# A change to a kernel

A Trainium2 kernel in raw Bass. Each change is traced through the code before it is run; then its result is given, and at the end why.

## The inputs

The reference program's inputs, by name, type and shape:

~~~text
x: float32 [8, 128, 512]
itok_B_3_7: int32 [8]
itok_Bx16_0_63: int32 [8, 16]
itok_B_207_1644: int32 [8]
L0_cond_weight: float32 [8, 512, 512]
L0_attn_wq: float32 [512, 512]
L0_attn_wk: float32 [512, 128]
L0_attn_wv: float32 [512, 128]
L0_attn_wo: float32 [512, 512]
L0_cond2_Wq: float32 [4096, 512]
L0_cond2_Wk: float32 [1024, 512]
L0_cond2_Wv: float32 [1024, 512]
L0_cond2_Wo: float32 [512, 4096]
L0_cond2_q_norm_w: float32 [128]
L0_cond2_k_norm_w: float32 [128]
L0_cond2_k_cache: float32 [64, 32, 8, 128]
L0_cond2_v_cache: float32 [64, 32, 8, 128]
L0_ffn_gate: float32 [8, 16]
L0_ffn_kernel: float32 [512, 512]
L0_ffn_bias: float32 [512]
L0_ffn_lora_A: float32 [16, 32, 512]
L0_ffn_lora_B: float32 [16, 512, 32]
L0_ffn_lora_A_shared: float32 [32, 512]
L0_ffn_lora_B_shared: float32 [512, 32]
~~~

## The kernel

This version passes the check below. Parts that the changes do not touch are left out, as marked.

~~~python
from contextlib import ExitStack
import numpy as np
import concourse.bass as bass
from concourse import mybir
F32 = mybir.dt.float32
R32 = mybir.dt.float32r
BF16 = mybir.dt.bfloat16
I32 = mybir.dt.int32
ALU = mybir.AluOpType
ACT = mybir.ActivationFunctionType
AX = mybir.AxisListType
P = 128
B = 8
D = 512
C = D // P
H1, KV1, HD1 = 32, 8, 16
R1 = H1 // KV1
QKV1 = (H1 + 2 * KV1) * HD1
SCALE1 = HD1 ** -0.5
STEPS = B * KV1
# ... lines 21 to 32 left out
PR1 = KV1 // 2
QCOLS = H1 * HD1
# ... lines 35 to 43 left out
def build_program(nc, I, out):
    ctx = ExitStack()
    with ctx:
# ... lines 47 to 56 left out
        pair = [ctx.enter_context(nc.psum_tensor(f"pair{i}", [P, 2, 512], F32)) for i in range(2)]
        b0, b1, b2, b3 = (pair[0][:, 0, :], pair[0][:, 1, :], pair[1][:, 0, :], pair[1][:, 1, :])
        b4, b5, b6, b7 = (t[:, :] for t in bank)
        xT_h = sb("xT_h", [P, C, B * P], R32)
        xT_l = sb("xT_l", [P, C, B * P], R32)
# ... lines 62 to 69 left out
        lw_raw = s1("lw_raw", [P, C, D])
        lw_h, lw_l = s1("lw_h", [P, C, D], R32), s1("lw_l", [P, C, D], R32)
# ... lines 72 to 74 left out
        wo_raw = sb("wo_raw", [P, R1, D], F32, raw)
# ... lines 76 to 86 left out
        xr = s1("xr", [P, C, P])
        tok_sb = s1("tok_sb", [P, D])
        k_sb = s1("k_sb", [P, KV1 * HD1])
# ... lines 90 to 93 left out
        vp = [s1(f"vp{k}", [P, KV1, 2 * HD1]) for k in range(3)]
        nm1 = [s1(f"nm1_{k}", [P, 4]) for k in range(3)]
        sum1 = [s1(f"sum1_{k}", [P, R1, KV1]) for k in range(2)]
# ... lines 97 to 161 left out
        def ev(name):
            if name not in sem_of:
                sem_of[name] = sem(name)
            return sem_of[name]
        def since(e, name, n):
            if n >= 1:
                e.wait_ge(ev(name), n)
        def f32(ap):
            return ap.bitcast(F32)
        def flat(ap):
            return ap.rearrange("p a b -> p (a b)")
        def token_cols(b):
# ... lines 174 to 180 stand in the diff
        def transposed1(e, n):
            e.wait_ge(ev("dv_t1"), n + 1 - steps_evicted_by_act(n + 1))
            since(e, "ac_t1", steps_evicted_by_act(n + 1))
        def phase1_done(e):
            e.wait_ge(ev("dv_x1T"), B)
            e.wait_ge(ev("ac_x1T"), B)
            e.wait_ge(ev("st_x1"), 16 * B)
# ... lines 188 to 196 left out
        def sync_program(e):
            lora_regs = [e.alloc_register(f"lora_id{k}") for k in range(B)]
            page_regs = [e.alloc_register(f"page{k}") for k in range(PAGES_ROW)]
            def load_ids():
                e.dma_start(ids[:, :], I["lora_ids"]).then_inc(ev("ld_ids"), 16)
            def load_x_t(b):
                since(e, "x_split", b)
                e.dma_start(xr[:, :, :], I["x_t"][:, :, token_cols(b)]).then_inc(ev("ld_xr"), 16)
            def load_lora_weight(b):
                if b == 0:
                    e.wait_ge(ev("ld_ids"), 16)
                    e.load(lora_regs, ids[0:1, :])
                if b == 1:
                    e.wait_ge(ev("dv_lw0"), C)
                since(e, "lw_split", b - 1)
                w = e.snap(lora_regs[b], min_val=0, max_val=7)
                if b == 0:
                    for c in range(C):
                        e.dma_start(lw_raw[:, c, :], I["lora_w"][bass.ds(w, 1), :, c, :].rearrange("a p n -> (a p) n"))\
                            .then_inc(ev(f"ld_lw0_{c}"), 16)
                else:
                    e.dma_start(lw_raw[:, :, :], I["lora_w"][bass.ds(w, 1), :, :, :].rearrange("a p c n -> (a p) c n"))\
                        .then_inc(ev("ld_lw"), 16)
            def load_weights1():
                for c in range(C):
                    e.dma_start(w_raw[:, c, :], I["w_qkv1"][:, c, :]).then_inc(ev(f"ld_wa_{c}"), 16)
            def load_lora_factor(m):
                since(e, "pe_leff", m - 1)
                src, half = I[("lora_a", "lora_b")[m // 2]], m % 2
                e.dma_start(la[m % 2], src[:, LH * half:LH * (half + 1)]).then_inc(ev(f"ld_la{m % 2}"), 16)
            def load_gate():
                e.wait_ge(ev("dv_gate0"), 1)
                for j in range(GJ):
                    e.dma_start(gate_bd[N_LORA * j:N_LORA * (j + 1), B * j:B * (j + 1)],
                                I["gate_t"]).then_inc(ev("ld_gate"), 16)
            def store_lora_factor(m):
                dst, half = (aeff_dram, beff_dram)[m // 2], m % 2
                e.wait_ge(ev("dv_leff"), m + 1)
                for k in range(2):
                    e.dma_start(dst.rearrange("j b n -> (j b) n")[:, LH * half + 512 * k:LH * half + 512 * (k + 1)],
                                leff[64 * k:64 * (k + 1), :]).then_inc(ev("st_leff"), 16)
            def store_table(n):
                e.wait_ge(ev("po_tabn"), 2 * (n + 1))
                e.dma_start(tabs_dram[:, :, HD2 * n:HD2 * (n + 1)].rearrange("b p d -> p b d"),
                            tab).then_inc(ev("st_tab"), 16)
            def store_x1(b):
                e.wait_ge(ev("dv_x1"), b + 1)
                e.dma_start(x1_dram[b, :, :], x1[:, :]).then_inc(ev("st_x1"), 16)
            def load_x(b):
                since(e, "dv_x1", b - 1)
                e.dma_start(x_in[b % 2][:, :], I["x"][b, :, :]).then_inc(ev(f"ld_x{b % 2}"), 16)
            def store_kT(b):
                since(e, f"ld_qk{b % 2}", 192 * (b // 2))
                e.wait_ge(ev("dv_kT"), b + 1)
                for part, src in enumerate((qkT_h, qkT_l)):
                    e.dma_start(qk_dram[b % 2, part, :, QCOLS:], f32(src[:, QCOLS:])).then_inc(ev("st_kT"), 16)
            def load_kT(b):
                e.wait_ge(ev("st_kT"), 32 * (b + 1))
                e.wait_ge(ev("dv_zero"), 4)
                since(e, "pe_s1", 8 * (b - 1))
                for half in range(2):
                    for n, part in enumerate((0, 1, 0)):
                        row = 64 * half + HD1 * n
                        src = qk_dram[b % 2, part, :, QCOLS:].rearrange("(r a d) t -> a d r t", a=2, d=HD1)
                        e.dma_start(f32(kbd[b % 2][row:row + HD1, :, half, :]), src[half, :, :, :])\
                            .then_inc(ev(f"ld_qk{b % 2}"), 16)
            def store_qT(b, part):
                e.wait_ge(ev(("ac_qT", "dv_qT")[part]), b + 1)
                e.dma_start(qk_dram[b % 2, part, :, 0:QCOLS], f32((qkT_h, qkT_l)[part][:, 0:QCOLS]))\
                    .then_inc(ev(f"st_qT{part}"), 16)
            def load_qT(b, part):
                e.wait_ge(ev(f"st_qT{part}"), 16 * (b + 1))
                for half in range(2):
                    for n in ((0, 1), (2,))[part]:
                        row = 64 * half + HD1 * n
                        src = qk_dram[b % 2, part, :, 0:QCOLS].rearrange("(a r d) n -> a d r n", a=2, d=HD1)
                        e.dma_start(f32(qst[b % 2][row:row + HD1, :, :]), src[half, :, :, :])\
                            .then_inc(ev(f"ld_qk{b % 2}"), 16)
            def load_cache(i):
# ... lines 276 to 290 left out
                for k in range(PAGES_ROW):
                    page = e.snap(page_regs[k], min_val=0, max_val=PAGES - 1)
                    j, c = k % (P // PAGE), k // (P // PAGE)
                    e.dma_start(kv[i % 2][PAGE * j:PAGE * (j + 1), c, :],
                                I["kv_cache"][g, bass.ds(page, 1), :, :].rearrange("a p n -> (a p) n"))\
                        .then_inc(ev(f"ld_kv{i % 2}"), 16)
            def load_weight(g, c, kind):
# ... lines 298 to 301 left out
                e.dma_start((wst, wost)[kind][:, :], (I["w_qkv2"], I["w_o2"])[kind][g, :, c, :])\
                    .then_inc(ev(f"ld_wg{kind}"), 16)
            def load_ffn():
# ... lines 305 to 314 left out
                e.dma_start(a_sh[:, :, :], I["a_shared"]).then_inc(ev("ld_f"), 16)
            def load_ffn_kernel(c):
                since(e, "po_kern", c)
                e.dma_start(kst[:, :], I["ffn_kernel"][:, c, :]).then_inc(ev("ld_kern"), 16)
            def load_ffn_b():
# ... lines 320 to 325 left out
                for b in range(B):
                    e.dma_start(b_eff[RANK:2 * RANK, b, :], I["b_shared"]).then_inc(ev("ld_b"), 16)
                    e.dma_start(b_eff[2 * RANK:2 * RANK + 1, b, :], I["bias"]).then_inc(ev("ld_b"), 16)
            def load_x1(b):
                if b == 0:
                    e.wait_ge(ev("dv_k_rope"), 2 * GROUPS)
                since(e, "dv_y", b - 1)
                e.dma_start(x1_in[b % 2][:, :], x1_dram[b, :, :]).then_inc(ev(f"ld_x1_{b % 2}"), 16)
            def store_y(b):
                e.wait_ge(ev("dv_y"), b + 1)
                e.dma_start(out[b, :, :], y[b % 2][:, :]).then_inc(ev(f"st_y{b % 2}"), 16)
            load_ids()
# ... lines 338 to 355 stand in the diff
            e.dma_start(inv_freq[:, :], I["inv_freq"].partition_broadcast(P)).then_inc(ev("ld_small"), 16)
            e.dma_start(qw[:, :], I["q_norm_w"].partition_broadcast(P)).then_inc(ev("ld_small"), 16)
# ... lines 358 to 388 stand in the diff
                if n == STEPS - 5:
                    load_cache(0)
            phase1_done(e)
            load_cache(1)
            for i in range(GROUPS):
                if i + 2 < GROUPS:
                    load_cache(i + 2)
# ... lines 396 to 415 left out
        def pool_program(e):
# ... lines 417 to 435 left out
            def split_wo1():
                e.wait_ge(ev("ld_wo"), 16)
                e.tensor_copy(wo_h[:, :, :], wo_raw[:, :, :]).then_inc(ev("po_wo1"), 1)
                e.wait_ge(ev("po_wo1"), 1)
                e.tensor_tensor(wo_l[:, :, :], wo_raw[:, :, :], f32(wo_h[:, :, :]), ALU.subtract)\
                    .then_inc(ev("po_wo1"), 1)
            def split_lora_weight(b):
                cols = token_cols(b)
                e.wait_ge(ev("dv_lw"), b)
                since(e, "pe_cond", b)
                e.tensor_tensor(lw_l[:, :, :], lw_raw[:, :, :], f32(lw_h[:, :, :]), ALU.subtract)\
                    .then_inc(ev("lw_split"), 1)
                e.wait_ge(ev("dv_xh"), b + 1)
                e.tensor_tensor(xT_l[:, :, cols], xr[:, :, :], f32(xT_h[:, :, cols]), ALU.subtract)\
                    .then_inc(ev("x_split"), 1)
            def inverse_rows(b):
                e.wait_ge(ev("dv_inv1"), b + 1)
                since(e, "dv_on", b)
                e.tensor_copy(inv_rows[:, :, :], inv1[:, :, :].broadcast_to([P, H1, HD1])).then_inc(ev("po_inv"), 1)
            def oT_low(b):
                e.wait_ge(ev("ac_oT"), b + 1)
                since(e, "pe_wo1", b)
                e.tensor_tensor(oT_l[:, :], on[:, :], f32(oT_h[:, :]), ALU.subtract).then_inc(ev("po_oT"), 1)
            def masks():
                e.wait_ge(ev("ld_small"), 64)
                e.wait_ge(ev("po_iota"), 2)
                link(e.tensor_copy(lens[:, :], lens_i[:, :]), "tab")
                link(e.tensor_scalar(out=pos[:, :], in0=lens[:, :], scalar1=tok_no[:, 0:1], scalar2=None,
                                     op0=ALU.add), "tab")
                for b in range(B):
                    e.tensor_scalar(out=key_mask[:, b, 0:CACHED], in0=key_no, scalar1=lens[:, b:b + 1],
                                    scalar2=MASKED, op0=ALU.is_ge, op1=ALU.mult).then_inc(ev("po_mask"), 1)
            def angles():
                link(e.tensor_tensor(ang, pos[:, :].unsqueeze(2).broadcast_to([P, B, HALF]),
                                     inv_freq[:, :].unsqueeze(1).broadcast_to([P, B, HALF]), ALU.mult), "tab")
                link(e.tensor_scalar(out=turns, in0=ang, scalar1=float(1 / (2 * np.pi)),
                                     scalar2=MAGIC_ROUND, op0=ALU.mult, op1=ALU.add), "tab")
                link(e.tensor_scalar(out=turns, in0=turns, scalar1=-MAGIC_ROUND, scalar2=None, op0=ALU.add), "tab")
                for part in TWO_PI_PARTS:
                    link(e.tensor_scalar(out=cos, in0=turns, scalar1=-part, scalar2=None, op0=ALU.mult), "tab")
                    link(e.tensor_tensor(ang, ang, cos, ALU.add), "tab")
                e.tensor_scalar(out=ang, in0=ang, scalar1=PI_SAFE, scalar2=-PI_SAFE,
                                op0=ALU.min, op1=ALU.max).then_inc(ev("po_ang"), 1)
            def table(n):
# ... lines 480 to 487 left out
                for half in range(2):
                    f = cos if t == 0 else (ang, sin)[half]
                    part = half if t == 0 else 1 - half
                    e.tensor_tensor(tab[:, :, HALF * half:HALF * (half + 1)], f,
                                    w[:, HALF * part:HALF * (part + 1)].unsqueeze(1).broadcast_to([P, B, HALF]),
                                    ALU.mult).then_inc(ev("po_tabn"), 1)
            def split_weight(g, c, kind):
# ... lines 495 to 497 left out
                e.tensor_tensor(lo[:, c, :], raw[:, :], f32(hi[:, c, :]), ALU.subtract).then_inc(ev(f"po_wg{kind}"), 1)
# ... lines 499 to 527 left out
            def split_v(i):
                e.wait_ge(ev("dv_vh"), i + 1)
                e.tensor_tensor(V_l[:, :, :], kv[i % 2][:, :, HD2:], f32(V_h[:, :, :]), ALU.subtract)\
# ... lines 531 to 535 left out
            def split_ffn_kernel(c):
                e.wait_ge(ev("dv_kern"), c + 1)
                e.tensor_tensor(kern_l[:, c, :], kst[:, :], f32(kern_h[:, c, :]), ALU.subtract)\
                    .then_inc(ev("po_kern"), 1)
            def split_ffn_a(n):
                r = slice(2 * n, 2 * n + 2)
                e.wait_ge(ev("dv_ah"), n + 1)
# ... lines 543 to 567 stand in the diff
                if n == STEPS + 4:
                    newton(0, (0,))
                    rope(0)
                    newton(0, (1, 2))
            phase1_done(e)
            split_v(0)
            for i in range(GROUPS):
# ... lines 575 to 591 left out
        def vector_program(e):
# ... lines 593 to 604 left out
            def x_high(b):
                e.wait_ge(ev("ld_xr"), 16 * (b + 1))
                e.tensor_copy(xT_h[:, :, token_cols(b)], xr[:, :, :]).then_inc(ev("dv_xh"), 1)
            def first_split():
                cols = token_cols(0)
                x_high(0)
                e.wait_ge(ev("dv_xh"), 1)
                e.tensor_tensor(xT_l[:, :, cols], xr[:, :, :], f32(xT_h[:, :, cols]), ALU.subtract)\
                    .then_inc(ev("x_split"), 1)
                for c in range(C):
                    e.wait_ge(ev("ac_lw0"), c + 1)
                    e.tensor_tensor(lw_l[:, c, :], lw_raw[:, c, :], f32(lw_h[:, c, :]), ALU.subtract)\
                        .then_inc(ev("dv_lw0"), 1)
            def weights1_low():
                for c in range(C):
                    e.wait_ge(ev("ac_wa"), c + 1)
                    e.tensor_tensor(wa_l[:, c, :], w_raw[:, c, :], f32(wa_h[:, c, :]), ALU.subtract)\
                        .then_inc(ev("dv_wa"), 1)
            def lora_weight_high(b):
                e.wait_ge(ev("ld_lw"), 16 * b)
# ... lines 625 to 630 stand in the diff
                e.tensor_copy(leff, b2).then_inc(ev("dv_leff"), 1)
            def hT_low(b):
                since(e, "pe_q1", b)
                e.wait_ge(ev("ac_hT"), b + 1)
                e.tensor_tensor(flat(hT_l[:, :, :]), b1, f32(flat(hT_h[:, :, :])), ALU.subtract).then_inc(ev("dv_hT"), 1)
            def kT_low(b):
                since(e, "st_kT", 32 * b)
                e.wait_ge(ev("ac_kT"), b + 1)
                e.tensor_tensor(qkT_l[:, QCOLS:], b1[:, 0:P], f32(qkT_h[:, QCOLS:]), ALU.subtract).then_inc(ev("dv_kT"), 1)
            def qT_low(b):
                since(e, "st_qT1", 16 * b)
                e.wait_ge(ev("ac_qT"), b + 1)
                e.tensor_tensor(qkT_l[:, 0:QCOLS], b1, f32(qkT_h[:, 0:QCOLS]), ALU.subtract).then_inc(ev("dv_qT"), 1)
# ... lines 644 to 662 left out
            def o1_norm(b):
                e.wait_ge(ev("pe_pv1"), 2 * (b + 1))
                e.wait_ge(ev("ac_invT"), b + 1)
                since(e, "po_oT", b)
                if b == 0:
                    e.wait_ge(ev("po_wo1"), 2)
                e.tensor_tensor(on[:, :], b3, invT[:, :], ALU.mult).then_inc(ev("dv_on"), 1)
            def residual1(b):
# ... lines 671 to 674 left out
                e.tensor_tensor(x1[:, :], b2, x_in[b % 2][:, :], ALU.add).then_inc(ev("dv_x1"), 1)
            def x1T_low(b):
                e.wait_ge(ev("ac_x1T"), b + 1)
                cols = token_cols(b)
                e.tensor_tensor(xT_l[:, :, cols], b2.rearrange("p (c t) -> p c t", c=C), f32(xT_h[:, :, cols]),
                                ALU.subtract).then_inc(ev("dv_x1T"), 1)
# ... lines 681 to 685 left out
            def new_v_low(i):
                e.wait_ge(ev("ac_vn"), i + 1)
                e.tensor_tensor(VN_l[i % 2][:, :], b5[:, HD2:2 * HD2], f32(VN_h[i % 2][:, :]), ALU.subtract)\
# ... lines 689 to 702 left out
            def rope(i, part):
# ... lines 704 to 706 left out
                tq = t[:, part, :].rearrange("p (o a d) -> p o a d", o=1, a=2).broadcast_to([P, R2, 2, HALF])
                tk = t[:, 2 + part, :].rearrange("p (a d) -> p a d", a=2)
                if part == 0:
# ... lines 710 to 724 left out
            def cached_kT_low(i):
                e.wait_ge(ev("ac_kt"), i + 1)
                e.tensor_tensor(KT_l[:, 0:CACHED], b0, f32(KT_h[:, 0:CACHED]), ALU.subtract).then_inc(ev("dv_kt"), 1)
            def q2T_low(i):
                e.wait_ge(ev("ac_qt"), i + 1)
                e.tensor_tensor(QT_l[:, :], b1, f32(QT_h[:, :]), ALU.subtract).then_inc(ev("dv_qt"), 1)
            def new_kT_low(i):
                e.wait_ge(ev("ac_ktn"), i + 1)
                e.tensor_tensor(KT_l[:, CACHED:], b4[:, 0:P], f32(KT_h[:, CACHED:]), ALU.subtract)\
# ... lines 734 to 754 left out
            def pT2_low(i, c):
                n = KC * i + c
                e.wait_ge(ev("ac_pt"), n + 1)
                e.tensor_tensor(PT_l[n % 3][:, :], (b6, b7, b2)[n % 3], f32(PT_h[n % 3][:, :]), ALU.subtract)\
                    .then_inc(ev("dv_pt"), 1)
            def o2_low(i):
                e.wait_ge(ev("ac_o"), i + 1)
                e.tensor_tensor(OT_l[:, :], b5, f32(OT_h[:, :]), ALU.subtract).then_inc(ev("dv_o"), 1)
# ... lines 763 to 781 left out
            def ffn_T_low(b):
                k = b % 2
                e.wait_ge(ev("ac_fT"), b + 1)
                e.tensor_tensor(flat(oT3_l[k][:, :, :]), (b0, b1)[k], f32(flat(oT3_h[k][:, :, :])), ALU.subtract)\
                    .then_inc(ev("dv_fT"), 1)
            def ffn_out(b):
                k = b % 2
                e.wait_ge(ev("pe_out"), b + 1)
                e.wait_ge(ev(f"ld_x1_{k}"), 16 * (b // 2 + 1))
                since(e, f"st_y{k}", 16 * (b // 2))
                e.tensor_tensor(y[k][:, :], (b2, b3)[k], x1_in[k][:, :], ALU.add).then_inc(ev("dv_y"), 1)
            zeros()
# ... lines 794 to 823 stand in the diff
                    pT1_out(n - STEP_LAG)
                if s == 0 and 0 <= b - 1 < B:
                    inverse1(b - 1)
                if n in FACTORS_AT:
                    lora_factor(1 + FACTORS_AT.index(n))
                k = n - (8 * (B - 2) + 2) - 2
                if 0 <= k < 2 * C:
                    split_weight(0, k // 2, k % 2)
                if n == STEPS + 4:
# ... lines 833 to 836 left out
                if n == STEPS + 7:
# ... lines 838 to 894 left out
        def scalar_program(e):
            def first_split():
                for c in range(C):
                    e.wait_ge(ev(f"ld_lw0_{c}"), 16)
                    e.activation(lw_h[:, c, :], lw_raw[:, c, :], ACT.Copy).then_inc(ev("ac_lw0"), 1)
# ... lines 900 to 903 left out
            def h1(b):
                e.wait_ge(ev("pe_cond"), b + 1)
                since(e, "pe_qT", b)
                e.activation(tok_sb[:, :], b0, ACT.Copy).then_inc(ev("ac_h"), 1)
            def hT_high(b):
                since(e, "pe_q1", b)
# ... lines 910 to 916 stand in the diff
                since(e, "pe_pv1", 2 * (b - 2))
                e.wait_ge(ev("dv_vzero"), 3)
                dst = vp[b % 3][:, :, :].rearrange("p (q a) (w d) -> p q a w d", a=2, w=2)
                for half in range(2):
                    e.activation(dst[:, :, half, half, :],
                                 v.rearrange("p (q a d) -> p q a d", a=2, d=HD1)[:, :, half, :], ACT.Copy)\
                        .then_inc(ev("ac_kv1"), 1)
            def q1_out(b):
                e.wait_ge(ev("pe_q1"), b + 1)
                since(e, "pe_hT", b + 1)
                e.activation(tok_sb[:, :], b0, ACT.Copy).then_inc(ev("ac_q1"), 1)
            def kT_high(b):
                since(e, "st_kT", 32 * b)
                e.wait_ge(ev("pe_kT"), b + 1)
                e.activation(qkT_h[:, QCOLS:], b1[:, 0:P], ACT.Copy).then_inc(ev("ac_kT"), 1)
            def qT_high(b):
                since(e, "st_qT0", 16 * b)
                e.wait_ge(ev("pe_qT"), b + 1)
                e.activation(qkT_h[:, 0:QCOLS], b1, ACT.Copy).then_inc(ev("ac_qT"), 1)
# ... lines 936 to 949 left out
            def invT_out(b):
                e.wait_ge(ev("pe_invT"), b + 1)
                since(e, "dv_on", b)
                e.activation(invT[:, :], b2, ACT.Copy).then_inc(ev("ac_invT"), 1)
# ... lines 954 to 957 left out
            def x1T_high(b):
                e.wait_ge(ev("pe_x1T"), b + 1)
                e.wait_ge(ev("pe_cond"), b + 1)
                e.activation(xT_h[:, :, token_cols(b)], b2.rearrange("p (c t) -> p c t", c=C), ACT.Copy)\
                    .then_inc(ev("ac_x1T"), 1)
# ... lines 963 to 977 left out
            def cached_kT_high(i):
                e.wait_ge(ev("pe_tk"), i + 1)
                since(e, "pe_s2", 4 * i)
                e.activation(KT_h[:, 0:CACHED], b0, ACT.Copy).then_inc(ev("ac_kt"), 1)
            def q2T_high(i):
                since(e, "pe_s2", 4 * i)
                e.wait_ge(ev("pe_tq"), i + 1)
                e.activation(QT_h[:, :], b1, ACT.Copy).then_inc(ev("ac_qt"), 1)
# ... lines 986 to 1004 left out
            def ffn_T_high(b):
# ... lines 1006 to 1011 left out
                e.activation(flat(oT3_h[k][:, :, :]), (b0, b1)[k], ACT.Copy).then_inc(ev("ac_fT"), 1)
# ... lines 1013 to 1024 left out
            weights1_high()
            h1(0)
            hT_high(0)
            kv1_out(0)
            q1_out(0)
            kT_high(0)
            qT_high(0)
# ... lines 1032 to 1063 stand in the diff
                if n == STEPS + 7:
                    cached_kT_high(0)
                    q2T_high(0)
                    new_kT_high(0)
            phase1_done(e)
            for i in range(GROUPS):
                nxt, prev = i + 1 < GROUPS, i > 0
# ... lines 1071 to 1100 left out
        def tensor_program(e):
            def split_mm(o, pairs, part=0, parts=1):
                size = len(pairs) // parts
                for n in range(size * part, size * (part + 1)):
                    ah, al, bh, bl = pairs[n]
                    e.matmul(o, ah, bh, start=(n == 0), stop=False)
                    e.matmul(o, ah, bl, start=False, stop=False)
                    last = e.matmul(o, al, bh, start=False, stop=(n == len(pairs) - 1))
                return last
# ... lines 1110 to 1113 left out
            def lora_factor(m):
                if m == 0:
                    e.wait_ge(ev("ld_gate"), 16 * GJ)
                e.wait_ge(ev(f"ld_la{m % 2}"), 16 * (m // 2 + 1))
                since(e, "dv_leff", m)
                for k in range(2):
                    last = e.matmul(b2[64 * k:64 * (k + 1), :], gate_bd[:, :], la[m % 2][:, 512 * k:512 * (k + 1)],
                                    start=True, stop=True)
                last.then_inc(ev("pe_leff"), 1)
            def cond(b, part):
                cols = token_cols(b)
                e.wait_ge(ev("x_split"), b + 1)
                if b > 0:
                    e.wait_ge(ev("lw_split"), b)
                since(e, "ac_q1", b)
                for c in range(2 * part, 2 * part + 2):
                    if b == 0:
                        e.wait_ge(ev("dv_lw0"), c + 1)
                    e.matmul(b0, xT_h[:, c, cols], lw_h[:, c, :], start=(c == 0), stop=False)
                    e.matmul(b0, xT_h[:, c, cols], lw_l[:, c, :], start=False, stop=False)
                    last = e.matmul(b0, xT_l[:, c, cols], lw_h[:, c, :], start=False, stop=(c == C - 1))
                if part == 1:
                    last.then_inc(ev("pe_cond"), 1)
            def h1T(b):
                e.wait_ge(ev("ac_h"), b + 1)
                e.wait_ge(ev("po_ident"), 1)
                since(e, "dv_qT", b)
# ... lines 1141 to 1154 stand in the diff
                    last = e.matmul(b0, hT_l[:, c, :], wa_h[:, c, 0:QCOLS], start=False, stop=(c == C - 1))
                if end == C:
# ... lines 1157 to 1163 stand in the diff
                e.wait_ge(ev("dv_kT"), b + 1)
                transpose4(b1, tok_sb[:, :]).then_inc(ev("pe_qT"), 1)
            def scores1(n):
                b, s = divmod(n, 8)
                pr, pair_of_r = s % PR1, s // PR1
                if s == 0:
                    e.wait_ge(ev(f"ld_qk{b % 2}"), 192 * (b // 2 + 1))
# ... lines 1171 to 1183 left out
            def pv1(group):
                b, pair_of_r = divmod(group, 2)
                transposed1(e, 4 * group + 3)
                e.wait_ge(ev("ac_kv1"), 3 * (b + 1))
                since(e, "dv_on", b)
                for half in range(2):
                    for pr in range(PR1):
                        o = b3[32 * pr:32 * (pr + 1), 256 * pair_of_r:256 * (pair_of_r + 1)]
                        last = e.matmul(o.rearrange("p (r t) -> p r t", r=2), vp[b % 3][:, 2 * pr + half, :],
                                        pT[(4 * group + pr) % 6][:, :, half, :], start=(half == 0), stop=(half == 1))
                last.then_inc(ev("pe_pv1"), 1)
            def inv1T(b):
                e.wait_ge(ev("po_inv"), b + 1)
                since(e, "dv_x1T", b)
                if b == 0:
                    e.wait_ge(ev("dv_leff"), 4)
                transpose4(b2, inv_rows[:, :, :].rearrange("p h d -> p (h d)")).then_inc(ev("pe_invT"), 1)
            def wo1(b, first, end):
                e.wait_ge(ev("po_oT"), b + 1)
                e.wait_ge(ev("ac_invT"), b + 1)
                for r in range(first, end):
                    t = slice(P * r, P * (r + 1))
                    e.matmul(b2, oT_h[:, t], wo_h[:, r, :], start=(r == 0), stop=False)
                    e.matmul(b2, oT_h[:, t], wo_l[:, r, :], start=False, stop=False)
                    last = e.matmul(b2, oT_l[:, t], wo_h[:, r, :], start=False, stop=(r == R1 - 1))
                if end == R1:
                    last.then_inc(ev("pe_wo1"), 1)
            def x1T(b):
                e.wait_ge(ev("dv_x1"), b + 1)
                transpose4(b2, x1[:, :]).then_inc(ev("pe_x1T"), 1)
            def proj(i, part):
                g, b = divmod(i, B)
                w = g % 2
                cols = token_cols(b)
                if i == 0:
                    e.wait_ge(ev("dv_s1"), 4 * STEPS)
                if part == 0:
                    e.wait_ge(ev("po_wg0"), C * (g + 1))
# ... lines 1222 to 1224 left out
                if part < 2:
                    for c in range(2 * part, 2 * part + 2):
                        e.matmul(b4, xT_h[:, c, cols], wg_h[w][:, c, 0:QC], start=(c == 0), stop=False)
                        e.matmul(b4, xT_h[:, c, cols], wg_l[w][:, c, 0:QC], start=False, stop=False)
                        last = e.matmul(b4, xT_l[:, c, cols], wg_h[w][:, c, 0:QC], start=False, stop=(c == C - 1))
                    if part == 1:
                        last.then_inc(ev("pe_q"), 1)
                else:
                    since(e, "dv_o", i - 1)
                    split_mm(b5[:, 0:2 * HD2],
                             [(xT_h[:, c, cols], xT_l[:, c, cols], wg_h[w][:, c, QC:], wg_l[w][:, c, QC:])
                              for c in range(C)]).then_inc(ev("pe_kv"), 1)
            def cached_kT(i):
# ... lines 1238 to 1241 left out
                for c in range(CACHED // P):
                    last = e.transpose(b0[:, P * c:P * (c + 1)], kv[i % 2][:, c, 0:HD2], ident[:, :])
                last.then_inc(ev("pe_tk"), 1)
            def q2T(i):
# ... lines 1246 to 1249 left out
                for h in range(R2):
                    last = e.transpose(b1[:, P * h:P * (h + 1)], qk[:, h, :, :].rearrange("p a d -> p (a d)"),
# ... lines 1252 to 1300 left out
            def wo2(i):
# ... lines 1302 to 1306 left out
                split_mm(b3, [(OT_h[:, P * h:P * (h + 1)], OT_l[:, P * h:P * (h + 1)],
                               wog_h[g % 2][:, h, :], wog_l[g % 2][:, h, :]) for h in range(R2)])\
                    .then_inc(ev("pe_wo2"), 1)
            def ffn_T(b):
                k = b % 2
                t = (b0, b1)[k]
# ... lines 1313 to 1319 left out
            def ffn_ax(b):
# ... lines 1321 to 1328 left out
                split_mm((b4, b5)[k][:, 0:2 * RANK],
# ... lines 1330 to 1349 left out
                e.transpose((b6, b7)[k][0:2 * RANK, 0:P], ax[:, :], ident[:, :]).then_inc(ev("pe_axT"), 1)
            def ffn_out(b):
                k = b % 2
                if b == 0:
                    e.wait_ge(ev("ld_b"), 16 * (GJ + 2 * B))
                    e.wait_ge(ev("po_ones"), 2)
                e.wait_ge(ev("ac_axT"), b + 1)
# ... lines 1357 to 1373 stand in the diff
                if 0 <= n - STEP_LAG < STEPS:
# ... lines 1375 to 1403 stand in the diff
                    proj(0, 0)
                    proj(0, 1)
                if n == STEPS + 3:
                    proj(0, 2)
                    cached_kT(0)
                if n == STEPS + 7:
# ... lines 1410 to 1412 left out
            for i in range(GROUPS):
# ... lines 1414 to 1420 left out
                if nxt:
                    for part in range(3):
                        proj(i + 1, part)
# ... lines 1424 to 1462 left out
def kernel(**inputs):
# ... lines 1464 to 1471 left out
    wo1 = a["L0_attn_wo"].reshape(KV1, R1, HD1, D).transpose(1, 0, 2, 3).reshape(H1 * HD1, D)
# ... lines 1473 to 1479 left out
    arrays = {
# ... lines 1481 to 1487 left out
        "w_o1": chunks(wo1),
# ... lines 1489 to 1504 left out
    I = {k: nc.dram_tensor(f"in_{k}", v.shape, mybir.dt.from_np(v.dtype), kind="ExternalInput").ap()
         for k, v in arrays.items()}
    out = nc.dram_tensor("out_y", (B, P, D), mybir.dt.float32, kind="ExternalOutput").ap()
    build_program(nc, I, out)
    r = run_bass_kernel_spmd(nc, [{f"in_{k}": v for k, v in arrays.items()}], core_ids=[0])
    return r.results[0]["out_y"]
~~~

## The check

Each version is built for the chip and then run in the instruction-level simulator with its race detector on. The run must end, and the outputs must be finite and agree with the reference within bounds. A version can fail by a data race, a semaphore race, a deadlock, NaN or inf, wrong values, a read of memory that it has not written, or a refusal by the build. The simulator fills memory that was never written with NaN and refuses most reads of bytes that still belong to an earlier tile.

## Change 1, to the kernel above

~~~diff
--- before.py
+++ after.py
@@ -174,7 +174,7 @@
             return slice(P * b, P * (b + 1))
         STEP_LAG = 2
         TICKS = STEPS + 11
-        FACTORS_AT = (1, 3, 5)
+        FACTORS_AT = (3, 5, 7)
         EVICTED_BY_ACT = (1, 5, 6)
         def steps_evicted_by_act(n):
             return sum(m % 8 in EVICTED_BY_ACT for m in range(n))
@@ -338,18 +338,19 @@
             load_x_t(0)
             load_lora_weight(0)
             load_weights1()
+            load_x_t(1)
+            load_lora_weight(1)
             load_lora_factor(0)
             load_gate()
-            load_x_t(1)
-            load_lora_weight(1)
-            e.dma_start(wo_raw[:, :, :], I["w_o1"]).then_inc(ev("ld_wo"), 16)
             load_lora_factor(1)
             store_kT(0)
+            e.dma_start(wo_raw[:, :, :], I["w_o1"]).then_inc(ev("ld_wo"), 16)
             load_kT(0)
             for part in range(2):
                 store_qT(0, part)
+            load_x_t(2)
+            for part in range(2):
                 load_qT(0, part)
-            load_x_t(2)
             load_lora_weight(2)
             e.dma_start(page_ids[:, :], I["page_ids"]).then_inc(ev("ld_pages"), 16)
             e.dma_start(lens_i[:, :], I["lens"].partition_broadcast(P)).then_inc(ev("ld_small"), 16)
@@ -358,31 +359,36 @@
             e.dma_start(kw[:, :], I["k_norm_w"].partition_broadcast(P)).then_inc(ev("ld_small"), 16)
             load_x(0)
             load_x(1)
-            store_lora_factor(0)
             load_lora_factor(2)
             for n in range(TICKS):
                 b, s = divmod(n, 8)
-                if s == 1 and 0 <= b - 2 < B:
-                    store_x1(b - 2)
-                if s == 1 and b + 3 < B:
-                    load_x_t(b + 3)
-                    load_lora_weight(b + 3)
+                if s == 0 and b + 1 < B:
+                    store_kT(b + 1)
+                if n == 0:
+                    load_x_t(3)
+                    load_lora_weight(3)
+                    store_lora_factor(0)
+                if s == 1 and b + 1 < B:
+                    load_kT(b + 1)
                 if s == 2 and b + 1 < B:
-                    store_kT(b + 1)
-                    load_kT(b + 1)
-                if s == 3 and b + 1 < B:
                     for part in range(2):
                         store_qT(b + 1, part)
+                    for part in range(2):
                         load_qT(b + 1, part)
+                if s == 3 and 0 <= b - 2 < B:
+                    store_x1(b - 2)
                 if s == 3 and 2 <= b < B:
                     load_x(b)
+                if s == 5 and b + 4 < B:
+                    load_x_t(b + 4)
+                    load_lora_weight(b + 4)
                 if n in FACTORS_AT:
                     m = 1 + FACTORS_AT.index(n)
                     store_lora_factor(m)
                     if m == 1:
                         load_lora_factor(3)
-                if s == 4 and 3 <= b < 7:
-                    store_table(b - 3)
+                if s == 7 and 2 <= b < 6:
+                    store_table(b - 2)
                 k = n - (8 * (B - 2) + 2)
                 if 0 <= k < 2 * C:
                     load_weight(0, k // 2, k % 2)
@@ -543,25 +549,23 @@
                 e.tensor_tensor(a_l[:, r, :, :], a_eff[:, r, :, :], f32(a_h[:, r, :, :]), ALU.subtract)\
                     .then_inc(ev("po_al"), 1)
             constants()
-            split_lora_weight(1)
             split_wo1()
             split_lora_weight(2)
             for n in range(TICKS):
                 b, s = divmod(n, 8)
-                if s == 4:
-                    if 0 <= b - 1 < B:
-                        oT_low(b - 1)
-                    if b + 3 < B:
-                        split_lora_weight(b + 3)
+                if s == 1 and b + 3 < B:
+                    split_lora_weight(b + 3)
+                if s == 3 and 0 <= b - 1 < B:
+                    oT_low(b - 1)
                 if s == 0:
                     if 0 <= b - 1 < B:
                         inverse_rows(b - 1)
-                    if b == 1:
-                        masks()
-                    if b == 2:
-                        angles()
-                    if 3 <= b < 7:
-                        table(b - 3)
+                if n == 5:
+                    masks()
+                if n == 13:
+                    angles()
+                if s == 4 and 2 <= b < 6:
+                    table(b - 2)
                 k = n - (8 * (B - 2) + 2) - 2
                 if 0 <= k < 2 * C:
                     split_weight(0, k // 2, k % 2)
@@ -625,6 +629,14 @@
                 since(e, "pe_cond", b)
                 e.tensor_copy(lw_h[:, :, :], lw_raw[:, :, :]).then_inc(ev("dv_lw"), 1)
                 x_high(b)
+            def second_split():
+                cols = token_cols(1)
+                lora_weight_high(1)
+                e.wait_ge(ev("dv_xh"), 2)
+                e.tensor_tensor(xT_l[:, :, cols], xr[:, :, :], f32(xT_h[:, :, cols]), ALU.subtract)\
+                    .then_inc(ev("x_split"), 1)
+                e.tensor_tensor(lw_l[:, :, :], lw_raw[:, :, :], f32(lw_h[:, :, :]), ALU.subtract)\
+                    .then_inc(ev("lw_split"), 1)
             def lora_factor(m):
                 since(e, "st_leff", 32 * m)
                 e.wait_ge(ev("pe_leff"), m + 1)
@@ -794,30 +806,32 @@
             first_split()
             weights1_low()
             hT_low(0)
+            kT_low(0)
+            second_split()
+            qT_low(0)
             lora_factor(0)
-            kT_low(0)
-            lora_weight_high(1)
-            qT_low(0)
             hT_low(1)
+            kT_low(1)
             lora_weight_high(2)
             max1(0)
             for n in range(TICKS):
                 b, s = divmod(n, 8)
                 if s == 0 and 0 <= b - 2 < B:
                     residual1(b - 2)
-                if s == 1 and b + 1 < B:
-                    kT_low(b + 1)
-                if s == 2:
+                if s == 1:
                     if b + 1 < B:
                         qT_low(b + 1)
+                    if b + 3 < B:
+                        lora_weight_high(b + 3)
+                if s == 2:
+                    if 0 <= b - 1 < B:
+                        o1_norm(b - 1)
                     if 0 <= b - 2 < B:
                         x1T_low(b - 2)
-                if s == 3 and 0 <= b - 1 < B:
-                    o1_norm(b - 1)
-                if s == 4 and b + 3 < B:
-                    lora_weight_high(b + 3)
-                if s == 5 and b + 2 < B:
+                if s == 3 and b + 2 < B:
                     hT_low(b + 2)
+                if s == 7 and b + 2 < B:
+                    kT_low(b + 2)
                 if n + 1 < STEPS:
                     max1(n + 1)
                 if 0 <= n - STEP_LAG < STEPS and (n - STEP_LAG) % 8 not in EVICTED_BY_ACT:
@@ -910,7 +924,7 @@
                 e.wait_ge(ev("pe_hT"), b + 1)
                 e.activation(flat(hT_h[:, :, :]), b1, ACT.Copy).then_inc(ev("ac_hT"), 1)
             def kv1_out(b):
-                k, v = b0[:, 0:KV1 * HD1], b0[:, KV1 * HD1:2 * KV1 * HD1]
+                k, v = b1[:, 0:KV1 * HD1], b1[:, KV1 * HD1:2 * KV1 * HD1]
                 e.wait_ge(ev("pe_kv1"), b + 1)
                 since(e, "pe_kT", b)
                 e.activation(k_sb[:, :], k, ACT.Copy).then_inc(ev("ac_kv1"), 1)
@@ -1032,32 +1046,36 @@
             h1(1)
             hT_high(1)
             kv1_out(1)
+            q1_out(1)
+            kT_high(1)
             for n in range(TICKS):
                 b, s = divmod(n, 8)
-                if s == 1 and b + 1 < B:
-                    q1_out(b + 1)
-                    kT_high(b + 1)
-                if s == 2:
+                if s == 1:
+                    if b + 2 < B:
+                        h1(b + 2)
                     if b + 1 < B:
                         qT_high(b + 1)
+                if s == 2:
+                    if 0 <= b - 1 < B:
+                        invT_out(b - 1)
                     if 0 <= b - 2 < B:
                         x1T_high(b - 2)
-                if s == 3 and 0 <= b - 1 < B:
-                    invT_out(b - 1)
-                if s == 4:
-                    if b + 2 < B:
-                        h1(b + 2)
+                if s == 3:
                     if 0 <= b - 1 < B:
                         oT_high(b - 1)
+                    if b + 2 < B:
+                        hT_high(b + 2)
                 if s == 5 and b + 2 < B:
-                    hT_high(b + 2)
+                    kv1_out(b + 2)
                 if s == 6 and b + 2 < B:
-                    kv1_out(b + 2)
+                    q1_out(b + 2)
+                if s == 7 and b + 2 < B:
+                    kT_high(b + 2)
                 if n < STEPS:
                     exp1(n)
                 if 0 <= n - STEP_LAG < STEPS and (n - STEP_LAG) % 8 in EVICTED_BY_ACT:
                     pT1_out(n - STEP_LAG)
-                if n == 22:
+                if n == 18:
                     sines()
                 if n == STEPS + 4:
                     squares(0)
@@ -1141,14 +1159,14 @@
                 transpose4(b1, tok_sb[:, :]).then_inc(ev("pe_hT"), 1)
             def kv1(b):
                 e.wait_ge(ev("dv_hT"), b + 1)
-                e.wait_ge(ev("ac_h"), b + 1)
                 if b == 0:
                     e.wait_ge(ev("dv_wa"), C)
-                split_mm(b0[:, 0:2 * KV1 * HD1],
+                split_mm(b1[:, 0:2 * KV1 * HD1],
                          [(hT_h[:, c, :], hT_l[:, c, :], wa_h[:, c, QCOLS:], wa_l[:, c, QCOLS:])
                           for c in range(C)]).then_inc(ev("pe_kv1"), 1)
             def q1(b, first, end):
-                e.wait_ge(ev("ac_kv1"), 3 * (b + 1))
+                e.wait_ge(ev("dv_hT"), b + 1)
+                e.wait_ge(ev("ac_h"), b + 1)
                 for c in range(first, end):
                     e.matmul(b0, hT_h[:, c, :], wa_h[:, c, 0:QCOLS], start=(c == 0), stop=False)
                     e.matmul(b0, hT_h[:, c, :], wa_l[:, c, 0:QCOLS], start=False, stop=False)
@@ -1157,7 +1175,6 @@
                     last.then_inc(ev("pe_q1"), 1)
             def k1T(b):
                 e.wait_ge(ev("ac_kv1"), 3 * (b + 1))
-                e.wait_ge(ev("dv_hT"), b + 1)
                 e.transpose(b1[:, 0:P], k_sb[:, :], ident[:, :]).then_inc(ev("pe_kT"), 1)
             def q1T(b):
                 e.wait_ge(ev("ac_q1"), b + 1)
@@ -1357,17 +1374,19 @@
                 e.matmul((b2, b3)[k], axT[k][:, :], b_eff[:, b, :], start=False, stop=True).then_inc(ev("pe_out"), 1)
             cond(0, 0)
             cond(0, 1)
-            lora_factor(0)
             h1T(0)
             kv1(0)
             q1(0, 0, C)
             k1T(0)
             q1T(0)
+            lora_factor(0)
             cond(1, 0)
             cond(1, 1)
             h1T(1)
             kv1(1)
-            q1(1, 0, 1)
+            q1(1, 0, C)
+            k1T(1)
+            cond(2, 0)
             scores1(0)
             for n in range(TICKS):
                 b, s = divmod(n, 8)
@@ -1375,29 +1394,35 @@
                     p1T(n - STEP_LAG)
                 if n + 1 < STEPS:
                     scores1(n + 1)
-                if s == 0 and b + 1 < B:
-                    q1(b + 1, 1, C)
-                    k1T(b + 1)
-                if s == 1:
+                if s == 0:
                     if b + 1 < B:
                         q1T(b + 1)
+                    if b + 2 < B:
+                        cond(b + 2, 1)
+                if s == 1:
                     if 0 <= b - 2 < B:
                         x1T(b - 2)
-                if s in (1, 3) and b + 2 < B:
-                    cond(b + 2, s // 2)
-                if s == 2 and 0 <= b - 1 < B:
-                    pv1(2 * (b - 1) + 1)
-                    inv1T(b - 1)
+                    if 0 <= b - 1 < B:
+                        inv1T(b - 1)
+                if s == 2:
+                    if 0 <= b - 1 < B:
+                        pv1(2 * (b - 1) + 1)
+                    if b + 2 < B:
+                        h1T(b + 2)
                 if s == 4 and b + 2 < B:
-                    h1T(b + 2)
-                if s in (5, 6, 7) and 0 <= b - 1 < B:
-                    wo1(b - 1, s - 5, (1, 2, 4)[s - 5])
+                    kv1(b + 2)
+                    q1(b + 2, 0, 1)
+                if s in (4, 5, 6, 7) and 0 <= b - 1 < B:
+                    wo1(b - 1, s - 4, s - 3)
                 if s == 5 and b + 2 < B:
-                    kv1(b + 2)
-                if s == 6 and b < B:
-                    pv1(2 * b)
-                if s == 7 and b + 2 < B:
-                    q1(b + 2, 0, 1)
+                    q1(b + 2, 1, C)
+                if s == 6:
+                    if b + 2 < B:
+                        k1T(b + 2)
+                    if b < B:
+                        pv1(2 * b)
+                if s == 7 and b + 3 < B:
+                    cond(b + 3, 0)
                 if n in FACTORS_AT:
                     lora_factor(1 + FACTORS_AT.index(n))
                 if n == STEPS:
~~~

### Trace

1. Hunks in the diff's order.
   - FACTORS_AT moves from (1,3,5) to (3,5,7); bank b2, `leff`, `st_leff`.
   - Sync prologue: x_t(1) and lora weight 1 load earlier, `wo_raw` later, x_t(2) before load_qT(0), store_lora_factor(0) into the loop.
   - Sync loop: store_kT, load_kT, qT, store_x1, x_t and table stores change ticks.
   - Pool: split_lora_weight(1) leaves; oT_low to s==3, masks, angles and tables re-timed.
   - Vector: new `second_split`; kT_low one block ahead; o1_norm(b-1) and x1T_low(b-2) both at s==2, o1_norm first.
   - Scalar: kv1_out reads b1; q1_out and kT_high earlier; invT_out(b-1) then x1T_high(b-2) at s==2; `sines` at 18.
   - Tensor: kv1 writes b1, waits re-cut; x1T(b-2) then inv1T(b-1) at s==1; wo1 over s 4 to 7; cond split over s7 and s0.

2. FACTORS_AT: at n=3 Vector's lora_factor(1) wants `st_leff` 32, which sync's n=0 store supplies. At n=7 it wants 96; the store of factor 2 sits at n=5. PE's use of b2 at n=3, 5, 7 ends before inv1T(0) at n=9, whose `dv_leff` 4 wait covers it. Closed.

3. Sync prologue: can it block? store_kT(0) waits `dv_kT` 1, and kT_low(0) needs hT, kv1, q1 and k1T of batch 0. x_t(2) waits `x_split` 2 from `second_split`, which needs `ld_lw` 16 (already issued) and `pe_cond` 1. Pool's split_wo1 waits for a load issued after store_kT(0). load_lora_weight(2) waits `lw_split` 1, also from `second_split`. Nothing here waits on its own successor.

4. `second_split`: is lw_h safe to read after only `dv_xh` 2? The copy of lw_h stands before x_high(1) on the same queue. The Trainium skill's PSUM page calls the VectorE queue strict FIFO, and the waited instruction is the later of the two. Its `x_split` and `lw_split` increments precede Pool's for batch 2, since Pool waits `dv_lw` 2 and `pe_cond` 2. The lw_l overwrite follows `pe_cond` 1. Closed.

5. Bank b1 as the kv1 target. hT_low(b) is the last reader of hT in b1; kv1 waits `dv_hT` b+1. kv1_out makes three increments, k and two v halves, and k1T waits `ac_kv1` 3(b+1). q1T waits `dv_kT` b+1, and h1T waits `dv_qT` b. Each writer follows the previous readers of the whole bank.

6. Bank b0. q1 waits `ac_h` b+1, so h1 has read. cond(b,0) waits `ac_q1` b, supplied by q1_out(b-1) at s==6 before cond at s==7. cond(3,0) runs at n=7 and cond(3,1) at n=8; in the printed lines nothing else writes b0 between them. tok_sb: h1(3) at n=9 waits `pe_qT` 3, met by q1T(2) at n=8.

7. K and q traffic. At n=8 store_kT(2) waits `dv_kT` 3 and `ld_qk0` 192; kT_low(2) ran at n=7 from k1T(2) at n=6. load_kT(2) at n=9 waits `pe_s1` 8, reached with scores1(7) at n=6. The `ld_qk0` count reaches 384 only after PE has passed its 192 wait. Closed.

8. lora weights: lora_weight_high(3) at n=1 waits `pe_cond` 3 (cond(2,1) at n=0) and load 3 issued at sync n=0. Load 4 at n=5 waits `lw_split` 3. Closed.

9. Output side, first trip, block 1. Pool's inverse_rows(0) at n=8; PE's inv1T(0) at n=9 has `since(e, "dv_x1T", 0)`, no wait. ACT's invT_out(0) at n=10, PE's pv1(1) at n=10, Vector's o1_norm(0) at n=10 waits `pe_pv1` 2 and `ac_invT` 1. Both arrive. ACT and Pool make oT at n=11, wo1(0) runs n=12 to 15, residual1(0) at n=16.

10. Same path, block 2: does inv1T(1) still find b2 free? PE at n=17 issues x1T(0), after `dv_x1` 1, then inv1T(1). That one has `since(e, "dv_x1T", b)` with b=1, so `dv_x1T` >= 1. The only printed increment is `.then_inc(ev("dv_x1T"), 1)` in x1T_low; phase1_done's `e.wait_ge(ev("dv_x1T"), B)` agrees with one per batch. So x1T_low(0) must finish first.

11. Where does x1T_low(0) sit? On Vector at n=18 (b=2, s=2), the new code issues `o1_norm(b - 1)` = o1_norm(1) and then `x1T_low(b - 2)` = x1T_low(0). o1_norm(1) opens with `e.wait_ge(ev("pe_pv1"), 4)` and `e.wait_ge(ev("ac_invT"), 2)`. pv1(3) is at PE n=18, behind inv1T(1). `ac_invT` 2 comes from invT_out(1), which waits `pe_invT` 2, the increment of inv1T(1) itself.

12. Is there another route? On ACT at n=18, `invT_out(b - 1)` also stands ahead of `x1T_high(b - 2)`, so `ac_x1T` 1, required by x1T_low(0), sits behind `pe_invT` 2 as well. Two cycles therefore close: inv1T(1) -> x1T_low(0) -> o1_norm(1) -> invT_out(1) -> inv1T(1), and inv1T(1) -> x1T_low(0) -> x1T_high(0) -> invT_out(1) -> inv1T(1). In the old order x1T_high(0) and x1T_low(0) stood at s==2, ahead of invT_out and o1_norm at s==3, and inv1T followed x1T on PE; that let the chain drain.

13. Remaining places: store_x1(0) at n=19 waits `dv_x1` 1. Pool's oT_low(1) at n=19 simply waits behind the cycle. masks at n=5, angles at n=13 and table(0) at n=20 keep their order; the full `sines` body is left out. None of this can break the cycle.

14. Weighing: the early accesses, b1 for kv1 the riskiest of them, are closed by waits. The stall at ticks 17 and 18 depends only on in-order queues and counts, so it happens on every schedule. PE should stop at inv1T(1), Vector at o1_norm(1) and ACT at invT_out(1); the forecast is a deadlock.

Verdict before the run: it deadlocks (chance of passing: 2 in 100).

### Result

The version deadlocked.

~~~text
DeadlockException: Deadlock detected!
simulate(): machine quiescent with 13 timeline(s) still parked — deadlock:
  Core 0: PE waits for DVE, DVE waits for PE.
  Core 0: PE is stuck at I-22537 (Matmult, kernel.py:1130): dv_x1T (Sem148) is 0 and must be >= 1. DVE I-13088 (TensorTensor, kernel.py:691) would add 1, but comes 2 instructions after I-13085, where DVE is stuck; 7 more instructions would add to it.
  Core 0: DVE is stuck at I-13085 (EventSemaphore, just before kernel.py:681): pe_pv1 (Sem210) is 3 and must be >= 4. PE I-22561 (Matmult, kernel.py:1209) would add 1, but comes 20 instructions after I-22537, where PE is stuck; 12 more instructions would add to it.
  Core 0: SP is stuck at I-278 (DMACopy, kernel.py:240): po_tabn (Sem138) is 0 and must be >= 2. PL I-9999 (TensorTensor, kernel.py:497) would add 1, but comes 4 instructions after I-9992, where PL is stuck; 7 more instructions would add to it.
  Core 0: ACT is stuck at I-18549 (EventSemaphore, just before kernel.py:967): pe_invT (Sem247) is 1 and must be >= 2. PE I-22540 (Matmult, kernel.py:1130) would add 1, but comes 3 instructions after I-22537, where PE is stuck; 6 more instructions would add to it.
  Core 0: PL is stuck at I-9992 (E
~~~

## Trying a fix

Steps 11 and 12 name this cycle: `dv_x1T` 0, `pe_pv1` 3 and `pe_invT` 1 are its three waits. Both s == 2 orders need swapping. Separately, `store_x1(7)` at s == 3 means n = 75, outside `range(75)`, so `st_x1` could never reach 128 in `phase1_done`.

~~~diff
--- before.py
+++ after.py
@@ -376,5 +376,5 @@
                     for part in range(2):
                         load_qT(b + 1, part)
-                if s == 3 and 0 <= b - 2 < B:
+                if s == 2 and 0 <= b - 2 < B:
                     store_x1(b - 2)
                 if s == 3 and 2 <= b < B:
@@ -825,8 +825,8 @@
                         lora_weight_high(b + 3)
                 if s == 2:
+                    if 0 <= b - 2 < B:
+                        x1T_low(b - 2)
                     if 0 <= b - 1 < B:
                         o1_norm(b - 1)
-                    if 0 <= b - 2 < B:
-                        x1T_low(b - 2)
                 if s == 3 and b + 2 < B:
                     hT_low(b + 2)
@@ -1057,8 +1057,8 @@
                         qT_high(b + 1)
                 if s == 2:
+                    if 0 <= b - 2 < B:
+                        x1T_high(b - 2)
                     if 0 <= b - 1 < B:
                         invT_out(b - 1)
-                    if 0 <= b - 2 < B:
-                        x1T_high(b - 2)
                 if s == 3:
                     if 0 <= b - 1 < B:
~~~

PE issues x1T(0) before inv1T(1), so x1T_high(0) and x1T_low(0) can now drain b2 before invT_out(1) and o1_norm(1) wait. The last store falls on n = 74, after residual1(7) at n = 72, and gives the eighth increment of 16. No wait is removed. The remaining risk is a later tick or a left-out wait that the first stall hid; the printed tail shows none. Chance of passing: 88 in 100.

The patched version passed the check.

The run confirms that the three hunks together end the stall; the patched version was not run on a chip. It cures the cycle and removes no wait. It gives up the change's order at s == 2, `o1_norm` and `invT_out` first, and one tick of the later `store_x1`. No run tested the store hunk alone, so the count argument carries it; `TICKS = STEPS + 12` would also reach n = 75.

## Why change 1 failed

The deciding rule is that an engine meets its waits in queue order, so a count that frees a bank must not be queued behind a consumer of the work that waits for it. It comes from the code and the message. In the passing kernel both x1T evictions stood at s == 2, ahead of `invT_out` and `o1_norm` at s == 3.

The second fault has its own rule: the tick range must reach the last batch of every deferred call. Before the change `store_x1` stood at s == 1, so batch 7 fell on n = 73, inside the range.

The same waits stand in the chip's instruction streams, so a chip would hang too (not run).

The trace in hindsight. Steps 10 to 12 decided it and hold. Step 12's two arrow chains leave out the direct one through `pv1(3)`, but step 11 gives it. Step 13 followed only `store_x1(0)`; the store of the last batch, 7, which falls at b = 9 and s == 3, was not counted, and that store was missing too. It placed Pool's `oT_low(1)` behind the cycle; the SP wait for `po_tabn` fits that, so this is likely. The first result shows that steps 2 to 9 blocked nothing before tick 17. It left the bank claims of steps 5 and 6 open beyond that point; the patched version keeps those bank assignments and waits and passed with the race detector on. Step 7 rested on the left-out `pe_s1` increment in `scores1`.

To carry over. When a schedule change reorders work of two batches that share a PSUM bank or another buffer, list the queue order for each engine and check that each wait for the buffer to be free is supplied by an instruction that is not queued behind a consumer of the waiting one, directly or through other engines. Then compute the tick of the last batch for every moved call and check that the loop reaches it.
